# A change to a kernel

A Trainium2 kernel in raw Bass. Each change is traced through the code before it is run; then its result is given, and at the end why.

## The inputs

From the reference program:

~~~python
kernel_name = 'mk_macaron_d1_jaxref_r8_874586'
_drawn_inputs = setup_inputs
def setup_inputs(seed: int=0):
    np.random.seed(seed)
    _w = jnp.asarray
    def _L0_attn_setup():
        import jax, jax.numpy as jnp
        import numpy as np
        B, T, C = (64, 32, 128)
        N_HEAD, HEAD_SIZE, KV_RANK = (16, 64, 128)
        BLOCK_SIZE = 32
        key = jax.random.key(seed)
        ks = jax.random.split(key, 5)
        HD = N_HEAD * HEAD_SIZE
        def init(k, shape):
            fan_in = shape[0]
            bound = 1.0 / np.sqrt(fan_in)
            return jax.random.uniform(k, shape, jnp.float32, -bound, bound)
        return {'x': jax.random.normal(ks[0], (B, T, C), jnp.float32), 'w_kv_down': init(ks[1], (C, KV_RANK)), 'w_kv_up': init(ks[2], (KV_RANK, 2 * HD)), 'w_q': init(ks[3], (C, HD)), 'w_out': init(ks[4], (HD, C))}
    _L0_attn_in = _L0_attn_setup()
    def _L0_ffn_setup():
        import jax, jax.numpy as jnp
        import numpy as np
        D_MODEL = 128
        HIDDEN = 512
        NUM_EXPERTS = 8
        TOP_K = 2
        NUM_SHARED = 2
        def _gelu(x):
            return jax.nn.gelu(x, approximate=False)
        key = jax.random.key(seed)
        ks = jax.random.split(key, 12)
        s = 0.02
        return {'x': jax.random.normal(ks[0], (2, 256, D_MODEL), dtype=jnp.float32), 'rW': jax.random.normal(ks[1], (D_MODEL, NUM_EXPERTS), dtype=jnp.float32) * s, 'rb': jnp.zeros((NUM_EXPERTS,), dtype=jnp.float32), 'W1': jax.random.normal(ks[2], (NUM_EXPERTS, D_MODEL, HIDDEN), dtype=jnp.float32) * s, 'b1': jnp.zeros((NUM_EXPERTS, HIDDEN), dtype=jnp.float32), 'W2': jax.random.normal(ks[3], (NUM_EXPERTS, HIDDEN, D_MODEL), dtype=jnp.float32) * s, 'b2': jnp.zeros((NUM_EXPERTS, D_MODEL), dtype=jnp.float32), 'sW1': jax.random.normal(ks[4], (NUM_SHARED, D_MODEL, HIDDEN), dtype=jnp.float32) * s, 'sb1': jnp.zeros((NUM_SHARED, HIDDEN), dtype=jnp.float32), 'sW2': jax.random.normal(ks[5], (NUM_SHARED, HIDDEN, D_MODEL), dtype=jnp.float32) * s, 'sb2': jnp.zeros((NUM_SHARED, D_MODEL), dtype=jnp.float32)}
    _L0_ffn_in = _L0_ffn_setup()
    _d = {'L0_attn_x': _L0_attn_in['x'], 'L0_attn_w_kv_down': _L0_attn_in['w_kv_down'], 'L0_attn_w_kv_up': _L0_attn_in['w_kv_up'], 'L0_attn_w_q': _L0_attn_in['w_q'], 'L0_attn_w_out': _L0_attn_in['w_out'], 'L0_ffn_rW': _L0_ffn_in['rW'], 'L0_ffn_rb': _L0_ffn_in['rb'], 'L0_ffn_W1': _L0_ffn_in['W1'], 'L0_ffn_b1': _L0_ffn_in['b1'], 'L0_ffn_W2': _L0_ffn_in['W2'], 'L0_ffn_b2': _L0_ffn_in['b2'], 'L0_ffn_sW1': _L0_ffn_in['sW1'], 'L0_ffn_sb1': _L0_ffn_in['sb1'], 'L0_ffn_sW2': _L0_ffn_in['sW2'], 'L0_ffn_sb2': _L0_ffn_in['sb2']}
    _x0 = _d['L0_attn_x']
    _d['L0_attn_x'] = jax.random.normal(jax.random.fold_in(jax.random.key(seed), 1), (1, 2048, 128), dtype=_x0.dtype)
    del _x0
    return _d
def setup_inputs(seed=0):
    import zlib
    import numpy as np
    out = dict(_drawn_inputs(seed))
    spreads = {'L0_ffn_rb': (0.0, 0.1),
     'L0_ffn_b1': (0.0, 0.465),
     'L0_ffn_b2': (0.0, 0.1),
     'L0_ffn_sb1': (0.0, 0.472),
     'L0_ffn_sb2': (0.0, 0.1)}
    factors = {'L0_attn_w_kv_down': 3.661,
     'L0_attn_w_kv_up': 3.688,
     'L0_attn_w_q': 8.0,
     'L0_attn_w_out': 3.715}
    for name, (base, spread) in spreads.items():
        noise = np.random.default_rng([zlib.crc32(name.encode()), seed]).standard_normal(out[name].shape)
        drawn = base * np.exp(spread * noise) if base else spread * noise
        out[name] = jnp.asarray(drawn.astype(out[name].dtype))
    for name, factor in factors.items():
        out[name] = (out[name] * factor).astype(out[name].dtype)
    return out
~~~

## The kernel

This version passes the check below. Parts that the changes do not touch are left out, as marked.

~~~python
from contextlib import ExitStack
import numpy as np
import concourse.bass as bass
from concourse import mybir
F32 = mybir.dt.float32
F32R = mybir.dt.float32r
BF16 = mybir.dt.bfloat16
ALU = mybir.AluOpType
ACT = mybir.ActivationFunctionType
AX = mybir.AxisListType
P = 128
BANK = 512
NEG = -1.0e30
BIG = 3.0e38
EPS = 1e-5
GQ = BANK // P
# ... lines 17 to 20 left out
def macaron_kernel(nc, x, w_kv_down, w_kv_up, w_q, w_out, rW, rb, W1, b1, W2, b2, sW1, sb1, sW2, sb2, out):
    T, C = x.shape[1], x.shape[2]
    TILES = T // P
    GROUPS = T // BANK
    HD = w_q.shape[1]
    DH = 64
    PAIRS = HD // (2 * DH)
    E, _, HID = W1.shape
    S = sW1.shape[0]
    ALL = E + S
    HT = HID // P
    SCALE = float(DH) ** -0.5
    STEPS = head_steps(TILES)
    NS = len(STEPS)
    CHUNKS = max_chunks(TILES)
    NC = len(CHUNKS)
# ... lines 37 to 39 left out
    def unit_ended(n):
        head, s = n // NS, n % NS
        return GROUPS * head + UNIT_LAST.index(s) if s in UNIT_LAST else None
# ... lines 43 to 52 stand in the diff
        def sb(name, shape, dt=F32):
            return ctx.enter_context(nc.sbuf_tensor(name, shape, dt))
        def sem(name):
            return ctx.enter_context(nc.semaphore(name))
        bank = [ctx.enter_context(nc.psum_tensor(f"bank{i}", [P, BANK], F32)) for i in range(8)]
        resid = sb("resid", [P, TILES, P])
        xn = sb("xn", [P, TILES, P])
        latT = xn[:].rearrange("p a c -> p (a c)")
        xnT = sb("xnT", [P, T])
# ... lines 62 to 68 stand in the diff
        b1T = sb("b1T", [P, ALL, HT])
        b2_sb = sb("b2_sb", [E, P])
        sb2_all = sb("sb2_all", [P, S, P])
        rw_sb = sb("rw_sb", [P, E])
        rb_all = sb("rb_all", [P, E])
# ... lines 74 to 83 stand in the diff
        mask_kq = sb("mask_kq", [P, P], BF16)
        wdown = sb("wdown", [P, P])
# ... lines 86 to 98 stand in the diff
        max_lo = sb("max_lo", [TILES, P], F32R)
# ... lines 100 to 124 stand in the diff
        lat_mm, lat_copied = sem("lat_mm"), sem("lat_copied")
# ... lines 126 to 138 stand in the diff
        out_tok = out.rearrange("o (a p) c -> p (o a) c", p=P)
        block = ctx.enter_context(nc.Block())
        @block.sync
        def _(sp):
            sp.dma_start(resid[:], x_tok).then_inc(x_loaded, 16)
            sp.dma_start(rw_sb[:], rW).then_inc(small_loaded, 16)
# ... lines 145 to 160 stand in the diff
                sp.dma_start(wpair[:, 0, :], w_kv_up[:, bass.ds(at, P)]).then_inc(wpair_loaded, 16)
                sp.dma_start(wpair[:, 2, :], w_kv_up[:, bass.ds(at + HD, P)]).then_inc(wpair_loaded, 16)
            def duplicate(h, n):
                lo, hi = HALF[h]
                o_lo, o_hi = OTHER[h]
                sp.wait_ge(hi_ready, PIECES * n + PIECES)
                sp.dma_start(k_hi2[h][o_lo:o_hi, :].bitcast(F32), k_hi2[h][lo:hi, :].bitcast(F32)).then_inc(dup_loaded, 16)
# ... lines 168 to 178 left out
            def pair_body(p, first=False, last=False):
                if first:
                    sp.wait_ge(consts_ready, 1)
                else:
                    sp.wait_ge(op_mm, ROUNDS * (UNITS * p - GROUPS))
                load_wo("A", p)
                if not first:
                    sp.wait_ge(op_mm, ROUNDS * UNITS * p)
                load_wo("B", p)
                if not last:
                    sp.wait_ge(proj_mm, PROJ * p + PROJ)
                    load_wpair(p + 1)
                duplicate("B", 2 * p + 1)
                max_rows("B", 2 * p + 1)
                if not last:
                    duplicate("A", 2 * p + 2)
                    max_rows("A", 2 * p + 2)
            pair_body(0, first=True)
# ... lines 197 to 203 stand in the diff
        def _(pool):
            pool.memset(ident[:], 0.0).then_inc(pool_step, 1)
            pool.memset(mask_qk[:], 0.0).then_inc(pool_step, 1)
            pool.memset(mask_kq[:], 0.0).then_inc(pool_step, 1)
            pool.memset(minus_half[:], -0.5).then_inc(pool_step, 1)
            pool.wait_ge(pool_step, 4)
            pool.affine_select(out=ident[:], in_=ident[:], compare_op=ALU.not_equal, fill=1.0, base=0,
                               pattern=[[-1, P]], channel_multiplier=1).then_inc(pool_step, 1)
            pool.affine_select(out=mask_qk[:], in_=mask_qk[:], compare_op=ALU.is_ge, fill=NEG, base=0,
# ... lines 213 to 230 stand in the diff
            pool.tensor_copy(ident_b[:], ident[:]).then_inc(consts_ready, 1)
# ... lines 232 to 270 stand in the diff
                        y_at = (f * GROUPS + g) * ALL + e
                        act.wait_ge(y_mm, y_at - 2 + 1 + CR_Y)
                        for ht in range(HT):
# ... lines 274 to 279 stand in the diff
                act.wait_ge(lat_mm, g + 1)
                act.activation(latT[:, g * BANK:(g + 1) * BANK], bank[4 + g][:], ACT.Copy).then_inc(lat_copied, 1)
            def round_piece(h, m, src):
                lo, hi = HALF[h]
                dst = (k_hi2, q_both)[m % 2][h]
                act.activation(dst[lo:hi, m // 2 * BANK:(m // 2 + 1) * BANK], src, ACT.Copy).then_inc(hi_ready, 1)
            def stage(pair, k):
                act.wait_ge(proj_mm, PROJ * pair + k + 1)
                if k < PIECES:
                    lo, hi = HALF["A"]
                    round_piece("A", k, bank[6][lo:hi, :])
                    act.activation(qk_stage[:, k % 2, k // 2 * BANK:(k // 2 + 1) * BANK], bank[6][:], ACT.Copy)\
                       .then_inc(staged, 1)
# ... lines 293 to 302 stand in the diff
                act.wait_ge(pv_mm, 2 * NS * p + last_step + 1 + CR_PV)
                if not (first and u < 2):
                    act.wait_ge(op_mm, ROUNDS * (unit - 1))
                act.activation(oT[:, u % 2, :], bank[2 + u % 2][0:DH + 1, :], ACT.Copy).then_inc(oT_copied, 1)
            def pair_body(p, first=False, last=False):
                for n in range(2 * NS):
                    s, head = n % NS, n // NS
                    g, j = STEPS[s]
# ... lines 311 to 318 stand in the diff
                        copy_oT(p, u, first)
                    if head == 0 and s < len(PIECE_SLOTS["A"]):
# ... lines 321 to 331 stand in the diff
                pair_body(p)
            pair_body(PAIRS - 1, last=True)
# ... lines 334 to 336 left out
        def _(dve):
            step = [0]
            def link(ins):
                step[0] += 1
                ins.then_inc(dve_step, 1)
                dve.wait_ge(dve_step, step[0])
            def over_channels(ap):
                return ap.rearrange("p (a o) -> p a o", o=1).broadcast_to([P, TILES, P])
# ... lines 345 to 371 stand in the diff
                rb_b = rb_all[:].rearrange("p (o e) -> p o e", o=1).broadcast_to([P, TILES, E])
                rev_b = rev[:].rearrange("p (o e) -> p o e", o=1).broadcast_to([P, TILES, E])
                link(dve.tensor_tensor(gate[:, G], gates, rb_b, ALU.add))
                for src, best, onehot in ((G, 1, OH1), (G2, 2, OH2)):
# ... lines 376 to 380 left out
                    link(dve.tensor_tensor(gate[:, KEY], gate[:, EQ], rev_b, ALU.mult))
                    link(dve.reduce_max(stat[:, 5, :], gate[:, KEY], axis=AX.X))
# ... lines 383 to 389 stand in the diff
                link(dve.tensor_tensor(stat[:, 2, :], ex, stat[:, 1, :], ALU.mult))
                link(dve.tensor_tensor(gate[:, EQ], gate[:, OH1], over_experts(stat[:, 1, :]), ALU.mult))
# ... lines 392 to 409 stand in the diff
                        y_at = (f * GROUPS + g) * ALL + e
                        dve.wait_ge(y_mm, y_at + 1 + CR_Y)
                        dve.wait_ge(y_added, y_at + CR_YA)
                        for t in range(GQ):
                            part = resid[:, bass.ds(g * GQ + t, 1), :].rearrange("p o c -> p (o c)")
                            weight = 0.5 / S if e >= E else \
                                gate[:, W, bass.ds(g * GQ + t, 1), e:e + 1].rearrange("p o e -> p (o e)")
                            ins = dve.scalar_tensor_tensor(
                                out=part, in0=bank[6 + e % 2][:, t * P:(t + 1) * P], scalar=weight, in1=part,
# ... lines 419 to 424 stand in the diff
            dve.wait_ge(x_loaded, 16)
# ... lines 426 to 457 left out
            def add_out(p, u, r):
                rounds = ROUNDS * (UNITS * p + u) + r
                dve.wait_ge(op_mm, rounds + 1)
                dve.wait_ge(op_added, rounds + CR_OP)
                o = bank[7][:, 0:RT * (C + 1)].rearrange("p (a d) -> p a d", d=C + 1)
                dve.reciprocal(recip[:, r % 2, :], o[:, :, C]).then_inc(recip_done, 1)
                dve.wait_ge(recip_done, rounds + 1)
                for t in range(RT):
                    part = resid[:, u % GROUPS * GQ + r * RT + t, :]
# ... lines 467 to 474 stand in the diff
            split_rows("A", 0, first=True)
            def pair_body(p, first=False, last=False):
                for n in range(2 * NS):
# ... lines 478 to 487 stand in the diff
                        if s == MAX_SLOT[here]:
                            reduce_last(number)
                        if s == ROW_SLOT[here]:
                            split_rows(nxt, number)
                    for r in range(ROUNDS):
                        u = unit_ended(n - COPY_LAG - 1 - r)
                        if u is not None and not (first and u < 0):
                            add_out(p, u, r)
            pair_body(0, first=True)
# ... lines 497 to 502 stand in the diff
            ffn(1)
        @block.tensor
        def _(pe):
            pe.sem_inc(y_mm, CR_Y)
            pe.sem_inc(pv_mm, CR_PV)
            def three_pass(dst, l_hi, l_lo, r_hi, r_lo):
                pe.matmul(dst, l_hi, r_hi, start=True, stop=False)
# ... lines 510 to 551 stand in the diff
                        for ht in range(HT):
                            ins = pe.matmul(bank[6 + e % 2][:, t * P:(t + 1) * P],
                                            hbuf[:, e % 2 * HT + ht, t * P:(t + 1) * P], w2[:, e, ht, :],
                                            start=ht == 0, stop=ht == HT - 1)
                    ins.then_inc(y_mm, 1)
                with pe.Fori(0, GROUPS) as g:
# ... lines 558 to 563 stand in the diff
                            cols = slice(ht * P, (ht + 1) * P)
                            three_pass(bank[ht][:], w1_hi[:, e, cols], w1_lo[:, e, cols], x_hi, x_lo)\
                                .then_inc(h_mm, 1)
# ... lines 567 to 577 stand in the diff
            pe.wait_ge(lat_copied, GROUPS)
            def project(pair, k):
                if k == 0:
# ... lines 581 to 586 stand in the diff
                              start=True, stop=True).then_inc(proj_mm, 1)
# ... lines 588 to 593 left out
            def max_chunk(h, n, c):
# ... lines 595 to 602 left out
                if diagonal:
                    ins = pe.matmul(dst[:, width - P:width], ident_b[:], mask_qk[:], start=False, stop=True)
                ins.then_inc(mx_mm, 1)
            def max_transpose(h, n):
# ... lines 607 to 612 stand in the diff
            for c in range(NC):
                max_chunk("A", 0, c)
            max_transpose("A", 0)
            def scores(p, n):
# ... lines 617 to 635 left out
                ins.then_inc(st_mm, 1)
            def weigh(p, n):
                head, s = n // NS, n % NS
                g, j = STEPS[s]
                at = max(GQ * g, j)
                u = GROUPS * head + g
# ... lines 642 to 655 stand in the diff
                pe.wait_ge(op_added, ROUNDS * unit + r + CR_OP)
# ... lines 657 to 664 left out
            def pair_body(p, first=False, last=False):
                for n in range(2 * NS):
                    s, head = n % NS, n // NS
                    here, nxt = "AB"[head], "BA"[head]
                    number = 2 * p + 1 + head
                    scores(p, n)
                    if not (last and head == 1):
                        if head == 1 and s < PROJ:
                            project(p + 1, s)
                        if s == CHUNK_FROM[here]:
                            pe.wait_ge(hi_ready, PIECES * (number + 1))
                        for c in range(2 * (s - CHUNK_FROM[here]), 2 * (s - CHUNK_FROM[here]) + 2):
                            if 0 <= c < NC:
# ... lines 678 to 685 stand in the diff
                            out_project(p, u, r)
            pair_body(0, first=True)
# ... lines 688 to 694 stand in the diff
_INS = ["L0_attn_x", "L0_attn_w_kv_down", "L0_attn_w_kv_up", "L0_attn_w_q", "L0_attn_w_out", "L0_ffn_rW",
# ... lines 696 to 711 left out
~~~

## The check

Each version is built for the chip and then run in the instruction-level simulator with its race detector on. The run must end, and the outputs must be finite and agree with the reference within bounds. A version can fail by a data race, a semaphore race, a deadlock, NaN or inf, wrong values, a read of memory that it has not written, or a refusal by the build. The simulator fills memory that was never written with NaN and refuses most reads of bytes that still belong to an earlier tile.

## Change 1, to the kernel above

~~~diff
--- before.py
+++ after.py
@@ -43,10 +43,13 @@
     PIECES = 2 * (T // BANK)
     PIECE_SLOTS = {"A": [[2 * i, 2 * i + 1] for i in range(PIECES // 2)], "B": [[i] for i in range(PIECES)]}
     PROJ = PIECES + T // BANK
+    V_SLOTS = [6, 8]
+    V_STEPS = T // BANK + len(V_SLOTS)
     CHUNK_FROM = {"A": 5, "B": 9}
     MAX_SLOT = {k: v + NC // 2 for k, v in CHUNK_FROM.items()}
     ROW_SLOT = {k: v + 1 for k, v in MAX_SLOT.items()}
-    COPY_LAG = 2
+    WEIGH_LAG = 2
+    COPY_LAG = WEIGH_LAG + 1
     ROUNDS = 2
     RT = GQ // ROUNDS
     with ExitStack() as ctx:
@@ -62,7 +65,6 @@
         xnT_hi = sb("xnT_hi", [P, T], F32R)
         xnT_lo = sb("xnT_lo", [P, T], F32R)
         qk_stage = sb("qk_stage", [P, 2, T])
-        w1_rest = sb("w1_rest", [P, TILES, P])
         w1_hi = sb("w1_hi", [P, ALL, HID], F32R)
         w1_lo = sb("w1_lo", [P, ALL, HID], F32R)
         w2 = sb("w2", [P, ALL, HT, P])
@@ -74,10 +76,13 @@
         hbuf = sb("hbuf", [P, 2 * HT, BANK])
         b1_rows = hbuf[0:ALL * HT, 2 * HT - 1, 0:P]
         stat = sb("stat", [P, 6, TILES])
+        bn = sb("bn", [P, TILES, 6])
+        mean_var = sb("mean_var", [P, TILES, 2])
         gate = sb("gate", [P, 7, TILES, E])
         rev = sb("rev", [P, E])
         wT = latT[0:E, :]
         minus_half = sb("minus_half", [P, TILES])
+        euler = sb("euler", [P, TILES])
         ident = sb("ident", [P, P])
         ident_b = sb("ident_b", [P, P], BF16)
         mask_qk = sb("mask_qk", [P, P], BF16)
@@ -86,13 +91,24 @@
         wpair = sb("wpair", [P, 3, P])
         wo_sum = {h: sb(f"wo_sum_{h}", [DH + 1, C + 1]) for h in "AB"}
         q_both = {"A": xnT_hi, "B": sb("q_both_B", [P, T], F32R)}
-        q_hi_m = {h: sb(f"q_hi_m_{h}", [DH + 2, T], F32R) for h in "AB"}
+        w1_hi_flat, w1_lo_flat = (w[:].rearrange("p e h -> p (e h)") for w in (w1_hi, w1_lo))
+        V1 = TILES * (DH + 1)
+        def by_tile(ap):
+            return ap.rearrange("p (a d) -> p a d", d=DH + 1)
+        q_hi_m = {"A": w1_hi_flat[0:DH + 2, 0:T],
+                  "B": sb("q_hi_m_B", [DH + 2, T], F32R)}
+        prob_hi = w1_hi_flat[:, T:2 * T].rearrange("p (r c) -> p r c", c=BANK)
+        prob_lo = w1_hi_flat[:, 2 * T:2 * T + 2 * BANK].rearrange("p (r c) -> p r c", c=BANK)
         k_hi2 = {"A": xnT_lo, "B": sb("k_hi2_B", [P, T], F32R)}
-        k_lo_1 = {h: sb(f"k_lo_1_{h}", [DH + 2, T], F32R) for h in "AB"}
-        v_one = {h: sb(f"v_one_{h}", [P, TILES, DH + 1]) for h in "AB"}
-        v_stage = hbuf[:, 6:8, :].rearrange("p a (b d) -> p (a b) d", d=DH)
-        prob = hbuf[:, 0:4, :]
-        oT = hbuf[0:DH + 1, 4:6, :]
+        k_lo_1 = {"A": w1_lo_flat[0:DH + 2, 0:T],
+                  "B": sb("k_lo_1_B", [DH + 2, T], F32R)}
+        v_hi_one = {"A": by_tile(w1_lo_flat[:, T:T + V1]),
+                    "B": sb("v_hi_one_B", [P, TILES, DH + 1], F32R)}
+        v_lo_0 = {"A": by_tile(w1_lo_flat[:, T + V1:T + 2 * V1]),
+                  "B": sb("v_lo_0_B", [P, TILES, DH + 1], F32R)}
+        v_stage = hbuf[:, 4:6, :].rearrange("p a (b d) -> p (a b) d", d=DH)
+        prob = hbuf[:, 0:2, :]
+        oT = hbuf[0:DH + 1, 2:4, :]
         max_part = sb("max_part", [P, TILES, GROUPS])
         max_q = sb("max_q", [P, TILES])
         max_hi = sb("max_hi", [TILES, P], F32R)
@@ -100,25 +116,29 @@
         recip = sb("recip", [P, 2, RT])
         HALF = {"A": (0, DH), "B": (DH, P)}
         OTHER = {"A": (DH, P), "B": (0, DH)}
+        SLOTS = 2 * T // HID
         def w1_raw(e):
-            if e < 2 * T // HID:
-                return qk_stage[:].rearrange("p a t -> p (a t)")[:, e * HID:(e + 1) * HID]
-            e -= 2 * T // HID
-            return w1_rest[:].rearrange("p a t -> p (a t)")[:, e * HID:(e + 1) * HID]
+            slot = e % SLOTS
+            return qk_stage[:].rearrange("p a t -> p (a t)")[:, slot * HID:(slot + 1) * HID]
+        def w1_raw_loads(f, e):
+            per_ffn = len([i for i in range(ALL) if i % SLOTS == e % SLOTS])
+            return f * per_ffn + e // SLOTS + 1
         def max_bank(h, use):
             return bank[4 + ("AB".index(h) * MU + use) % 2]
         x_loaded, small_loaded, out_stored = sem("x_loaded"), sem("small_loaded"), sem("out_stored")
-        w1_loaded = sem("w1_loaded")
-        w2_loaded = sem("w2_loaded")
-        pool_passed = sem("pool_passed")
+        w1_loaded = [sem(f"w1_loaded_{i}") for i in range(SLOTS)]
+        w2_loaded = [sem(f"w2_loaded_{e}") for e in range(ALL)]
         pool_step, consts_ready = sem("pool_step"), sem("consts_ready")
         dve_step = sem("dve_step")
         var_ready, rstd_ready, xn_ready = sem("var_ready"), sem("rstd_ready"), sem("xn_ready")
         xnT_mm, xnT_copied, xnT_split = sem("xnT_mm"), sem("xnT_copied"), sem("xnT_split")
+        xnT_rounded, prob_split, v_lo_ready = sem("xnT_rounded"), sem("prob_split"), sem("v_lo_ready")
+        v_hi_ready, head_A_tiles = sem("v_hi_ready"), sem("head_A_tiles")
         w1_hi_ready, w1_lo_ready = sem("w1_hi_ready"), sem("w1_lo_ready")
         gate_mm, gap_ready, gap_exp = sem("gate_mm"), sem("gap_ready"), sem("gap_exp")
         gate_ready, wT_mm, wT_copied, bias_mm = sem("gate_ready"), sem("wT_mm"), sem("wT_copied"), sem("bias_mm")
         b1_mm, b1T_ready = sem("b1_mm"), sem("b1T_ready")
+        bn_done = sem("bn_done")
         bias_read, rows_split, recip_done = (
             sem("bias_read"), sem("rows_split"), sem("recip_done"))
         h_mm, gelu_done, y_mm, y_added = sem("h_mm"), sem("gelu_done"), sem("y_mm"), sem("y_added")
@@ -126,13 +146,13 @@
         wpair_loaded = sem("wpair_loaded")
         wo_loaded = {h: sem(f"wo_loaded_{h}") for h in "AB"}
         proj_mm, staged = sem("proj_mm"), sem("staged")
-        hi_ready, v_ready, lo_ready, dup_loaded = sem("hi_ready"), sem("v_ready"), sem("lo_ready"), sem("dup_loaded")
+        hi_ready, lo_ready, dup_loaded = sem("hi_ready"), sem("lo_ready"), sem("dup_loaded")
         mx_mm, mx_read, max_ready = sem("mx_mm"), sem("mx_read"), sem("max_ready")
         rows_ready, rows_loaded = sem("rows_ready"), sem("rows_loaded")
         st_mm, exp_done, pv_mm, oT_copied = sem("st_mm"), sem("exp_done"), sem("pv_mm"), sem("oT_copied")
         op_mm, op_added = sem("op_mm"), sem("op_added")
         CR_GELU, CR_Y, CR_YA = HT, 2, 2
-        CR_ST, CR_PV, CR_O, CR_MX, CR_OP = 2, 4, 2, 2, 1
+        CR_ST, CR_PV, CR_O, CR_MX, CR_OP, CR_PS = 2, 4, 2, 2, 1, 2
         UNITS = 2 * GROUPS
         resid_flat = resid[:].rearrange("p a c -> p (a c)")
         x_tok = x.rearrange("o (a p) c -> p (o a) c", p=P)
@@ -145,16 +165,20 @@
             sp.dma_start(rb_all[:], rb.rearrange("(a e) -> a e", a=1).broadcast_to([P, E])).then_inc(small_loaded, 16)
             sp.dma_start(b1_rows[0:E * HT, :], b1.rearrange("e (h p) -> (e h) p", p=P)).then_inc(small_loaded, 16)
             sp.dma_start(b1_rows[E * HT:ALL * HT, :], sb1.rearrange("e (h p) -> (e h) p", p=P)).then_inc(small_loaded, 16)
-            for e in range(ALL):
-                src = W1[e] if e < E else sW1[e - E]
-                sp.dma_start(w1_raw(e), src).then_inc(w1_loaded, 16)
+            def load_w1(f, experts):
+                for e in experts:
+                    if e >= SLOTS:
+                        sp.wait_ge(w1_lo_ready, f * ALL + e - SLOTS + 1)
+                    sp.dma_start(w1_raw(e), W1[e] if e < E else sW1[e - E]).then_inc(w1_loaded[e % SLOTS], 16)
+            load_w1(0, range(SLOTS))
             for s in range(S):
                 sp.dma_start(sb2_all[:, s, :], sb2[s:s + 1, :].broadcast_to([P, P])).then_inc(small_loaded, 16)
             sp.dma_start(b2_sb[:], b2).then_inc(small_loaded, 16)
             sp.dma_start(wdown[:], w_kv_down).then_inc(small_loaded, 16)
             for e in range(ALL):
                 src = W2[e] if e < E else sW2[e - E]
-                sp.dma_start(w2[:, e, :, :], src.rearrange("(h p) d -> p h d", p=P)).then_inc(w2_loaded, 16)
+                sp.dma_start(w2[:, e, :, :], src.rearrange("(h p) d -> p h d", p=P)).then_inc(w2_loaded[e], 16)
+            load_w1(0, range(SLOTS, ALL))
             def load_wpair(pair):
                 at = pair * P
                 sp.dma_start(wpair[:, 1, :], w_q[:, bass.ds(at, P)]).then_inc(wpair_loaded, 16)
@@ -197,7 +221,10 @@
             with sp.Fori(1, PAIRS - 1) as p:
                 pair_body(p)
             pair_body(PAIRS - 1, last=True)
-            sp.wait_ge(y_added, CR_YA + 2 * GROUPS * ALL)
+            sp.wait_ge(lo_ready, PIECES * 2 * PAIRS)
+            sp.wait_ge(hi_ready, PIECES * 2 * PAIRS)
+            load_w1(1, range(ALL))
+            sp.wait_ge(bias_read, 2 * GROUPS)
             sp.dma_start(out_tok, resid[:]).then_inc(out_stored, 16)
             sp.wait_ge(out_stored, 16)
         @block.gpsimd
@@ -213,18 +240,20 @@
                                pattern=[[-1, P]], channel_multiplier=1).then_inc(pool_step, 1)
             pool.affine_select(out=mask_kq[:], in_=mask_kq[:], compare_op=ALU.is_ge, fill=NEG, base=0,
                                pattern=[[1, P]], channel_multiplier=-1).then_inc(pool_step, 1)
-            pool.wait_ge(pool_step, 7)
-            for h in "AB":
-                pool.memset(k_lo_1[h][DH:DH + 2, :].bitcast(F32), -1.0).then_inc(pool_step, 1)
-                pool.wait_ge(pool_step, 8 + 3 * "AB".index(h))
-                pool.memset(v_one[h][:, :, DH:DH + 1], 1.0).then_inc(pool_step, 1)
-                pool.wait_ge(pool_step, 9 + 3 * "AB".index(h))
+            pool.memset(euler[:], float(np.e)).then_inc(pool_step, 1)
+            pool.wait_ge(pool_step, 8)
+            def surroundings(h, done, signal):
+                for n, (tile, value) in enumerate(((k_lo_1[h][DH:DH + 2, :], -1.0),
+                                                   (v_hi_one[h][:, :, DH:DH + 1], 1.0),
+                                                   (v_lo_0[h][:, :, DH:DH + 1], 0.0))):
+                    pool.memset(tile.bitcast(F32), value).then_inc(signal, 1)
+                    pool.wait_ge(signal, done + n + 1)
+            surroundings("B", 8, pool_step)
+            for n, h in enumerate("AB"):
                 pool.memset(wo_sum[h][:], 0.0).then_inc(pool_step, 1)
-                pool.wait_ge(pool_step, 10 + 3 * "AB".index(h))
-            pool.wait_ge(pool_step, 13)
-            for h in "AB":
+                pool.wait_ge(pool_step, 12 + 2 * n)
                 pool.memset(wo_sum[h][DH:DH + 1, C:C + 1], 1.0).then_inc(pool_step, 1)
-            pool.wait_ge(pool_step, 15)
+                pool.wait_ge(pool_step, 13 + 2 * n)
             for e in range(E):
                 pool.memset(rev[:, e:e + 1], float(E - e)).then_inc(pool_step, 1)
             pool.wait_ge(pool_step, 15 + E)
@@ -232,39 +261,46 @@
             def rstd(norm):
                 pool.wait_ge(var_ready, norm + 1)
                 pool.tensor_tensor(stat[:, 4, :], stat[:, 3, :], minus_half[:], ALU.pow).then_inc(rstd_ready, 1)
+            def second_choice(f):
+                pool.wait_ge(gap_ready, f + 1)
+                pool.tensor_tensor(stat[:, 4, :], euler[:], stat[:, 0, :], ALU.pow).then_inc(gap_exp, 1)
+            def split_w1(f, e):
+                pool.wait_ge(w1_loaded[e % SLOTS], 16 * w1_raw_loads(f, e))
+                pool.tensor_copy(w1_hi[:, e, :], w1_raw(e)).then_inc(w1_hi_ready, 1)
+                pool.wait_ge(w1_hi_ready, f * ALL + e + 1)
+                pool.tensor_tensor(w1_lo[:, e, :], w1_raw(e), w1_hi[:, e, :].bitcast(F32), ALU.subtract)\
+                    .then_inc(w1_lo_ready, 1)
             rstd(0)
+            for e in range(ALL):
+                split_w1(0, e)
+                if e == 1:
+                    second_choice(0)
             rstd(1)
-            def pair_body(p):
-                pool.wait_ge(st_mm, 2 * NS * p + 1)
-                pool.wait_ge(pv_mm, 2 * NS * p + CR_PV)
-                pool.wait_ge(staged, PROJ * p + PROJ)
-                pool.sem_inc(pool_passed, 1)
-                pool.tensor_copy(v_one["B"][:, :, 0:DH], v_stage).then_inc(v_ready, 1)
-                pool.wait_ge(v_ready, p + 1)
-                pool.sem_inc(pool_passed, 1)
-            with pool.Fori(0, PAIRS) as p:
-                pair_body(p)
+            pool.wait_ge(lat_mm, GROUPS)
+            surroundings("A", 0, head_A_tiles)
+            pool.wait_ge(pv_mm, 2 * NS * (PAIRS - 1) + NS + CR_PV)
+            for e in range(T // HID):
+                split_w1(1, e)
+            pool.wait_ge(pv_mm, 2 * NS * PAIRS + CR_PV)
             rstd(2)
+            for e in range(T // HID, ALL):
+                split_w1(1, e)
+                if e == T // HID:
+                    second_choice(1)
         @block.scalar
         def _(act):
             act.sem_inc(gelu_done, CR_GELU)
             act.sem_inc(exp_done, CR_ST)
             act.sem_inc(oT_copied, CR_O)
-            def copy_xnT(norm):
+            def copy_xnT(norm, rounded=False):
                 for g in range(GROUPS):
+                    cols = slice(g * BANK, (g + 1) * BANK)
                     act.wait_ge(xnT_mm, GROUPS * norm + g + 1)
-                    act.activation(xnT[:, g * BANK:(g + 1) * BANK], bank[g][:], ACT.Copy).then_inc(xnT_copied, 1)
+                    act.activation(xnT[:, cols], bank[g][:], ACT.Copy).then_inc(xnT_copied, 1)
+                    if rounded:
+                        act.activation(xnT_hi[:, cols], bank[g][:], ACT.Copy).then_inc(xnT_rounded, 1)
             def ffn(f):
-                copy_xnT(2 * f)
-                if f == 0:
-                    for e in range(ALL):
-                        act.wait_ge(w1_loaded, 16 * ALL)
-                        act.activation(w1_hi[:, e, :], w1_raw(e), ACT.Copy).then_inc(w1_hi_ready, 1)
-                act.wait_ge(gap_ready, f + 1)
-                act.activation(gate[:, 4, :, 0], stat[:, 0, :], ACT.Exp).then_inc(gap_exp, 1)
-                for g in range(GROUPS):
-                    act.wait_ge(wT_mm, GROUPS * f + g + 1)
-                    act.activation(wT[:, g * BANK:(g + 1) * BANK], bank[g][0:E, :], ACT.Copy).then_inc(wT_copied, 1)
+                copy_xnT(2 * f, rounded=True)
                 act.wait_ge(b1T_ready, 1)
                 with act.Fori(0, GROUPS) as g:
                     for e in range(ALL):
@@ -274,6 +310,9 @@
                             act.wait_ge(h_mm, y_at * HT + ht + 1)
                             act.activation(hbuf[:, e % 2 * HT + ht, :], bank[ht][:], ACT.Gelu,
                                            bias=b1T[:, e, ht:ht + 1]).then_inc(gelu_done, 1)
+                for g in range(GROUPS):
+                    act.wait_ge(wT_mm, GROUPS * f + g + 1)
+                    act.activation(wT[:, g * BANK:(g + 1) * BANK], bank[g][0:E, :], ACT.Copy).then_inc(wT_copied, 1)
             ffn(0)
             copy_xnT(1)
             for g in range(GROUPS):
@@ -293,10 +332,14 @@
                 else:
                     tiles = slice(GQ * (k - PIECES), GQ * (k - PIECES) + GQ)
                     v = bank[6][:].rearrange("p (a d) -> p a d", a=GQ)
-                    act.activation(v_one["A"][:, tiles, 0:DH], v[:, :, 0:DH], ACT.Copy)
+                    act.activation(v_hi_one["A"][:, tiles, 0:DH], v[:, :, 0:DH], ACT.Copy).then_inc(v_hi_ready, 1)
                     act.activation(v_stage[:, tiles, :], v[:, :, DH:P], ACT.Copy).then_inc(staged, 1)
+            act.wait_ge(xnT_split, 1)
             for k in range(PROJ):
                 stage(0, k)
+            def round_v(p, half):
+                tiles = slice(half * TILES // 2, (half + 1) * TILES // 2)
+                act.activation(v_hi_one["B"][:, tiles, 0:DH], v_stage[:, tiles, :], ACT.Copy).then_inc(v_hi_ready, 1)
             def copy_oT(p, u, first=False):
                 unit = UNITS * p + u
                 last_step = NS * (u // GROUPS) + UNIT_LAST[u % GROUPS]
@@ -311,8 +354,10 @@
                     at = max(GQ * g, j)
                     width = (GQ * g + GQ - at) * P
                     act.wait_ge(st_mm, 2 * NS * p + n + 1)
-                    act.wait_ge(pv_mm, 2 * NS * p + n + 1)
-                    act.activation(prob[:, n % 4, 0:width], bank[n % 2][:, 0:width], ACT.Exp, scale=SCALE)\
+                    act.wait_ge(prob_split, 2 * NS * p + n - 2 + 1 + CR_PS)
+                    act.activation(prob[:, n % 2, 0:width], bank[n % 2][:, 0:width], ACT.Exp, scale=SCALE)
+                    act.wait_ge(pv_mm, 2 * NS * p + n - 4 + 1 + CR_PV)
+                    act.activation(prob_hi[:, n % 4, 0:width], bank[n % 2][:, 0:width], ACT.Exp, scale=SCALE)\
                        .then_inc(exp_done, 1)
                     u = unit_ended(n - COPY_LAG)
                     if u is not None and not (first and u < 0):
@@ -321,11 +366,15 @@
                         for m in PIECE_SLOTS["A"][s]:
                             lo, hi = HALF["B"]
                             round_piece("B", m, qk_stage[lo:hi, m % 2, m // 2 * BANK:(m // 2 + 1) * BANK])
+                    if head == 0 and s in V_SLOTS:
+                        if s == V_SLOTS[0]:
+                            act.wait_ge(pv_mm, 2 * NS * p + CR_PV)
+                        round_v(p, V_SLOTS.index(s))
                     if head == 1 and s < PROJ and not last:
                         if s == 0:
                             act.wait_ge(lo_ready, PIECES * (2 * p + 2))
                         if s == PIECES:
-                            act.wait_ge(v_ready, p + 1)
+                            act.wait_ge(v_lo_ready, V_STEPS * p + V_STEPS)
                         stage(p + 1, s)
             pair_body(0, first=True)
             with act.Fori(1, PAIRS - 1) as p:
@@ -345,27 +394,30 @@
             def over_experts(ap):
                 return ap.rearrange("p (a o) -> p a o", o=1).broadcast_to([P, TILES, E])
             def norm(n):
-                link(dve.reduce_sum(stat[:, 1, :], resid[:], axis=AX.X))
-                link(dve.tensor_scalar(stat[:, 2, :], stat[:, 1, :], 1.0 / C, None, ALU.mult))
-                link(dve.tensor_tensor(xn[:], resid[:], over_channels(stat[:, 2, :]), ALU.subtract))
-                square = xnT[:].rearrange("p (a c) -> p a c", c=P)
-                link(dve.tensor_tensor(square, xn[:], xn[:], ALU.mult))
-                link(dve.reduce_sum(stat[:, 1, :], square, axis=AX.X))
-                dve.tensor_scalar(stat[:, 3, :], stat[:, 1, :], 1.0 / C, EPS, ALU.mult, ALU.add).then_inc(var_ready, 1)
+                for t in range(TILES):
+                    dve.bn_stats(bn[:, t, :], resid[:, t, :]).then_inc(bn_done, 1)
+                for t in range(TILES):
+                    dve.wait_ge(bn_done, TILES * n + t + 1)
+                    ins = dve.bn_aggr(mean_var[:, t, :], bn[:, t, :])
+                link(ins)
+                dve.tensor_scalar(stat[:, 3, :], mean_var[:, :, 1], EPS, None, ALU.add).then_inc(var_ready, 1)
                 dve.wait_ge(rstd_ready, n + 1)
-                dve.tensor_tensor(xn[:], xn[:], over_channels(stat[:, 4, :]), ALU.mult).then_inc(xn_ready, 1)
-            def split_xnT(n):
-                dve.wait_ge(xnT_copied, GROUPS * (n + 1))
-                link(dve.tensor_copy(xnT_hi[:], xnT[:]))
-                dve.tensor_tensor(xnT_lo[:], xnT[:], xnT_hi[:].bitcast(F32), ALU.subtract).then_inc(xnT_split, 1)
+                for t in range(TILES):
+                    ins = dve.tensor_scalar(xn[:, t, :], resid[:, t, :], mean_var[:, t, 0:1], stat[:, 4, t:t + 1],
+                                            ALU.subtract, ALU.mult)
+                    if t % GQ == GQ - 1:
+                        ins.then_inc(xn_ready, 1)
             def ffn(f):
                 norm(2 * f)
-                split_xnT(2 * f)
+                for g in range(GROUPS):
+                    cols = slice(g * BANK, (g + 1) * BANK)
+                    dve.wait_ge(xnT_copied, GROUPS * 2 * f + g + 1)
+                    dve.wait_ge(xnT_rounded, GROUPS * f + g + 1)
+                    ins = dve.tensor_tensor(xnT_lo[:, cols], xnT[:, cols], xnT_hi[:, cols].bitcast(F32), ALU.subtract)
+                ins.then_inc(xnT_split, 1)
                 if f == 0:
-                    for e in range(ALL):
-                        dve.wait_ge(w1_hi_ready, e + 1)
-                        dve.tensor_tensor(w1_lo[:, e, :], w1_raw(e), w1_hi[:, e, :].bitcast(F32), ALU.subtract)\
-                           .then_inc(w1_lo_ready, 1)
+                    dve.wait_ge(b1_mm, 1)
+                    dve.tensor_copy(b1T[:].rearrange("p e h -> p (e h)"), bank[5][:, 0:ALL * HT]).then_inc(b1T_ready, 1)
                 G, EQ, KEY, OH1, G2, OH2, W = range(7)
                 dve.wait_ge(gate_mm, f + 1)
                 gates = bank[4][:, 0:TILES * E].rearrange("p (a e) -> p a e", e=E)
@@ -383,7 +435,7 @@
                     link(dve.tensor_tensor(gate[:, onehot], gate[:, KEY], over_experts(stat[:, 5, :]), ALU.is_equal))
                 dve.tensor_tensor(stat[:, 0, :], stat[:, 2, :], stat[:, 1, :], ALU.subtract).then_inc(gap_ready, 1)
                 dve.wait_ge(gap_exp, f + 1)
-                ex = gate[:, G2, :, 0]
+                ex = stat[:, 4, :]
                 link(dve.tensor_scalar(stat[:, 3, :], ex, 1.0, None, ALU.add))
                 link(dve.reciprocal(stat[:, 5, :], stat[:, 3, :]))
                 link(dve.tensor_scalar(stat[:, 1, :], stat[:, 5, :], 0.5, None, ALU.mult))
@@ -392,18 +444,11 @@
                 link(dve.tensor_tensor(gate[:, KEY], gate[:, OH2], over_experts(stat[:, 2, :]), ALU.mult))
                 dve.tensor_tensor(gate[:, W], gate[:, EQ], gate[:, KEY], ALU.add).then_inc(gate_ready, 1)
                 if f == 0:
-                    dve.wait_ge(b1_mm, 1)
-                    dve.tensor_copy(b1T[:].rearrange("p e h -> p (e h)"), bank[5][:, 0:ALL * HT]).then_inc(b1T_ready, 1)
                     dve.wait_ge(small_loaded, 16 * (6 + S))
                     link(dve.tensor_tensor(sb2_all[:, 0, :], sb2_all[:, 0, :], sb2_all[:, 1, :], ALU.add))
                 shared = sb2_all[:, 0:1, :].broadcast_to([P, TILES, P])
                 link(dve.scalar_tensor_tensor(out=resid[:], in0=shared, scalar=0.5 / S, in1=resid[:],
                                               op0=ALU.mult, op1=ALU.add))
-                for g in range(GROUPS):
-                    dve.wait_ge(bias_mm, GROUPS * f + g + 1)
-                    part = resid_flat[:, g * BANK:(g + 1) * BANK]
-                    dve.tensor_tensor(part, bank[6 + g % 2][:], part, ALU.add).then_inc(bias_read, 1)
-                dve.wait_ge(bias_read, GROUPS * (f + 1))
                 dve.wait_ge(gate_ready, f + 1)
                 with dve.Fori(0, GROUPS) as g:
                     for e in range(ALL):
@@ -419,6 +464,12 @@
                                 op0=ALU.mult, op1=ALU.add)
                         ins.then_inc(y_added, 1)
                 dve.wait_ge(y_added, (f + 1) * GROUPS * ALL + CR_YA)
+                for g in range(GROUPS):
+                    dve.wait_ge(bias_mm, GROUPS * f + g + 1)
+                    part = resid_flat[:, g * BANK:(g + 1) * BANK]
+                    dve.tensor_tensor(part, bank[4 + g][:], part, ALU.add).then_inc(bias_read, 1)
+                dve.wait_ge(bias_read, GROUPS * (f + 1))
+            dve.sem_inc(prob_split, CR_PS)
             dve.sem_inc(y_added, CR_YA)
             dve.sem_inc(mx_read, CR_MX)
             dve.sem_inc(op_added, CR_OP)
@@ -467,8 +518,29 @@
                     ins = dve.scalar_tensor_tensor(out=part, in0=o[:, t, 0:C], scalar=recip[:, r % 2, t:t + 1],
                                                    in1=part, op0=ALU.mult, op1=ALU.add)
                 ins.then_inc(op_added, 1)
+            def split_v_A(pair, i):
+                tiles = slice(GQ * i, GQ * i + GQ)
+                v = bank[6][:].rearrange("p (a d) -> p a d", a=GQ)[:, :, 0:DH]
+                dve.wait_ge(v_hi_ready, V_STEPS * pair + i + 1)
+                dve.wait_ge(staged, PROJ * pair + PIECES + i + 1)
+                dve.tensor_tensor(v_lo_0["A"][:, tiles, 0:DH], v, v_hi_one["A"][:, tiles, 0:DH].bitcast(F32),
+                                  ALU.subtract).then_inc(v_lo_ready, 1)
+            def split_v_B(p, half):
+                tiles = slice(half * TILES // 2, (half + 1) * TILES // 2)
+                dve.wait_ge(v_hi_ready, V_STEPS * p + GROUPS + half + 1)
+                dve.tensor_tensor(v_lo_0["B"][:, tiles, 0:DH], v_stage[:, tiles, :],
+                                  v_hi_one["B"][:, tiles, 0:DH].bitcast(F32), ALU.subtract).then_inc(v_lo_ready, 1)
+            def split_prob(p, n):
+                g, j = STEPS[n % NS]
+                width = (GQ * g + GQ - max(GQ * g, j)) * P
+                dve.wait_ge(exp_done, 2 * NS * p + n + 1 + CR_ST)
+                dve.wait_ge(pv_mm, 2 * NS * p + n - 2 + 1 + CR_PV)
+                dve.tensor_tensor(prob_lo[:, n % 2, 0:width], prob[:, n % 2, 0:width],
+                                  prob_hi[:, n % 4, 0:width].bitcast(F32), ALU.subtract).then_inc(prob_split, 1)
             for m in range(PIECES):
                 split_lo("A", 0, m, 0)
+            for i in range(GROUPS):
+                split_v_A(0, i)
             for c in range(NC):
                 reduce_chunk("A", 0, c)
             reduce_last(0)
@@ -478,10 +550,16 @@
                     s, head = n % NS, n // NS
                     here, nxt = "AB"[head], "BA"[head]
                     number = 2 * p + 1 + head
+                    if not (first and n == 0):
+                        split_prob(p, n - 1)
+                    if head == 0 and s in V_SLOTS:
+                        split_v_B(p, V_SLOTS.index(s))
                     if not (last and head == 1):
                         if s < len(PIECE_SLOTS[here]):
                             for m in PIECE_SLOTS[here][s]:
                                 split_lo(nxt, number, m, p + head)
+                        if head == 1 and PIECES <= s < PROJ:
+                            split_v_A(p + 1, s - PIECES)
                         for c in range(2 * (s - CHUNK_FROM[here]), 2 * (s - CHUNK_FROM[here]) + 2):
                             if 0 <= c < NC:
                                 reduce_chunk(nxt, number, c)
@@ -497,6 +575,7 @@
             with dve.Fori(1, PAIRS - 1) as p:
                 pair_body(p)
             pair_body(PAIRS - 1, last=True)
+            split_prob(PAIRS, -1)
             for r in range(ROUNDS):
                 add_out(PAIRS, -1, r)
             dve.wait_ge(op_added, ROUNDS * UNITS * PAIRS + CR_OP)
@@ -510,42 +589,26 @@
                 pe.matmul(dst, l_hi, r_lo, start=False, stop=False)
                 return pe.matmul(dst, l_lo, r_hi, start=False, stop=True)
             def transpose_xn(n):
-                pe.wait_ge(xn_ready, n + 1)
                 for g in range(GROUPS):
+                    pe.wait_ge(xn_ready, GROUPS * n + g + 1)
                     for t in range(GQ):
                         ins = pe.transpose(bank[g][:, t * P:(t + 1) * P], xn[:, g * GQ + t, :], ident[:])
                     ins.then_inc(xnT_mm, 1)
             def ffn(f):
                 transpose_xn(2 * f)
-                pe.wait_ge(xnT_copied, GROUPS * (2 * f + 1))
                 if f == 0:
                     pe.wait_ge(small_loaded, 16 * (6 + S))
                     pe.transpose(bank[5][:, 0:ALL * HT], b1_rows, ident[0:ALL * HT, 0:ALL * HT]).then_inc(b1_mm, 1)
                 for t in range(TILES):
+                    if t % GQ == 0:
+                        pe.wait_ge(xnT_copied, GROUPS * 2 * f + t // GQ + 1)
                     ins = pe.matmul(bank[4][:, t * E:(t + 1) * E], xnT[:, t * P:(t + 1) * P], rw_sb[:],
                                     start=True, stop=True)
                 ins.then_inc(gate_mm, 1)
-                pe.wait_ge(gate_ready, f + 1)
-                for g in range(GROUPS):
-                    for t in range(GQ):
-                        ins = pe.transpose(bank[g][0:E, t * P:(t + 1) * P], gate[:, 6, g * GQ + t, :], ident[:])
-                    ins.then_inc(wT_mm, 1)
-                pe.wait_ge(wT_copied, GROUPS * (f + 1))
-                for g in range(GROUPS):
-                    if g >= 2:
-                        pe.wait_ge(bias_read, GROUPS * f + g - 1)
-                    for t in range(GQ):
-                        tile = g * GQ + t
-                        ins = pe.matmul(bank[6 + g % 2][:, t * P:(t + 1) * P], wT[:, tile * P:(tile + 1) * P],
-                                        b2_sb[:], start=True, stop=True)
-                    ins.then_inc(bias_mm, 1)
-                pe.wait_ge(bias_read, GROUPS * (f + 1))
                 pe.wait_ge(xnT_split, f + 1)
-                if f == 0:
-                    pe.wait_ge(w1_lo_ready, ALL)
-                    pe.wait_ge(w2_loaded, 16 * ALL)
                 def second_layer(g, e):
                     y_at = (f * GROUPS + g) * ALL + e
+                    pe.wait_ge(w2_loaded[e], 16)
                     pe.wait_ge(gelu_done, y_at * HT + HT + CR_GELU)
                     pe.wait_ge(y_added, y_at - 2 + 1 + CR_YA)
                     for t in range(GQ):
@@ -558,6 +621,7 @@
                     x_hi = xnT_hi[:, bass.ds(g * BANK, BANK)]
                     x_lo = xnT_lo[:, bass.ds(g * BANK, BANK)]
                     for e in range(ALL):
+                        pe.wait_ge(w1_lo_ready, f * ALL + e + 1)
                         for ht in range(HT):
                             at = ((f * GROUPS + g) * ALL + e) * HT + ht
                             pe.wait_ge(gelu_done, at - HT + 1 + CR_GELU)
@@ -567,11 +631,26 @@
                         if e >= 1:
                             second_layer(g, e - 1)
                     second_layer(g, ALL - 1)
+                pe.wait_ge(gate_ready, f + 1)
+                pe.wait_ge(gelu_done, (f + 1) * GROUPS * ALL * HT + CR_GELU)
+                for g in range(GROUPS):
+                    for t in range(GQ):
+                        ins = pe.transpose(bank[g][0:E, t * P:(t + 1) * P], gate[:, 6, g * GQ + t, :], ident[:])
+                    ins.then_inc(wT_mm, 1)
+                for g in range(GROUPS):
+                    pe.wait_ge(wT_copied, GROUPS * f + g + 1)
+                    if g == 2:
+                        pe.wait_ge(y_added, (f + 1) * GROUPS * ALL + CR_YA)
+                    for t in range(GQ):
+                        tile = g * GQ + t
+                        ins = pe.matmul(bank[4 + g][:, t * P:(t + 1) * P], wT[:, tile * P:(tile + 1) * P],
+                                        b2_sb[:], start=True, stop=True)
+                    ins.then_inc(bias_mm, 1)
             pe.wait_ge(consts_ready, 1)
             ffn(0)
             transpose_xn(1)
             pe.wait_ge(xnT_copied, 2 * GROUPS)
-            pe.wait_ge(y_added, GROUPS * ALL + CR_YA)
+            pe.wait_ge(bias_read, GROUPS)
             for g in range(GROUPS):
                 pe.matmul(bank[4 + g][:], wdown[:], xnT[:, g * BANK:(g + 1) * BANK], start=True, stop=True)\
                   .then_inc(lat_mm, 1)
@@ -581,6 +660,8 @@
                     pe.wait_ge(wpair_loaded, 48 * pair + 48)
                 if not (k == 0 and isinstance(pair, int) and pair == 0):
                     pe.wait_ge(staged, PROJ * pair + k)
+                    if k > PIECES:
+                        pe.wait_ge(v_lo_ready, V_STEPS * pair + k - PIECES)
                 if k < PIECES:
                     src = latT if k % 2 == 0 else xnT
                     pe.matmul(bank[6][:], wpair[:, k % 2, :], src[:, k // 2 * BANK:(k // 2 + 1) * BANK],
@@ -607,6 +688,7 @@
                 pe.wait_ge(max_ready, n + 1)
                 pe.wait_ge(mx_read, MU * n + NC - 2 + 1 + CR_MX)
                 pe.transpose(max_bank(h, NC)[0:TILES, 0:P], max_q[:], ident[:]).then_inc(mx_mm, 1)
+            pe.wait_ge(head_A_tiles, 3)
             for k in range(PROJ):
                 project(0, k)
             pe.wait_ge(hi_ready, PIECES)
@@ -642,14 +724,17 @@
                 if j == 0:
                     pe.wait_ge(oT_copied, UNITS * p + u - 2 + 1 + CR_O)
                 if s == 0:
-                    if head % 2 == 1:
-                        pe.wait_ge(v_ready, p + 1)
-                    else:
-                        pe.wait_ge(staged, PROJ * p + PROJ)
-                pe.wait_ge(exp_done, 2 * NS * p + n + 1 + CR_ST)
-                pe.matmul(bank[2 + u % 2][0:DH + 1, (at - GQ * g) * P:BANK], v_one["AB"[head % 2]][:, j, :],
-                          prob[:, n % 4, 0:(GQ * g + GQ - at) * P],
-                          start=j == 0, stop=j == GQ * g + GQ - 1).then_inc(pv_mm, 1)
+                    done = GROUPS if head % 2 == 0 else V_STEPS
+                    pe.wait_ge(v_lo_ready, V_STEPS * p + done)
+                pe.wait_ge(prob_split, 2 * NS * p + n + 1 + CR_PS)
+                h = "AB"[head % 2]
+                cols = slice(0, (GQ * g + GQ - at) * P)
+                dst = bank[2 + u % 2][0:DH + 1, (at - GQ * g) * P:BANK]
+                hi, lo = v_hi_one[h][:, j, :], v_lo_0[h][:, j, :]
+                pe.matmul(dst, hi, prob_hi[:, n % 4, cols], start=j == 0, stop=False)
+                pe.matmul(dst, lo, prob_hi[:, n % 4, cols], start=False, stop=False)
+                pe.matmul(dst, hi, prob_lo[:, n % 2, cols], start=False,
+                          stop=j == GQ * g + GQ - 1).then_inc(pv_mm, 1)
             def out_project(p, u, r):
                 unit = UNITS * p + u
                 pe.wait_ge(oT_copied, unit + 1 + CR_O)
@@ -678,8 +763,8 @@
                                 max_chunk(nxt, number, c)
                         if s == ROW_SLOT[here]:
                             max_transpose(nxt, number)
-                    if not (first and n == 0):
-                        weigh(p, n - 1)
+                    if not (first and n < WEIGH_LAG):
+                        weigh(p, n - WEIGH_LAG)
                     for r in range(ROUNDS):
                         u = unit_ended(n - COPY_LAG - 1 - r)
                         if u is not None and not (first and u < 0):
@@ -688,7 +773,8 @@
             with pe.Fori(1, PAIRS - 1) as p:
                 pair_body(p)
             pair_body(PAIRS - 1, last=True)
-            weigh(PAIRS, -1)
+            for n in range(-WEIGH_LAG, 0):
+                weigh(PAIRS, n)
             for r in range(ROUNDS):
                 out_project(PAIRS, -1, r)
             ffn(1)
~~~

### Trace

1. Hunks in order.
- Constants: `V_SLOTS`, `V_STEPS`=4+2=6, `WEIGH_LAG`=2, `COPY_LAG`=3.
- Buffers: `w1_rest` goes. `bn`, `mean_var`, `euler` come. `q_hi_m["A"]`, `prob_hi`, `prob_lo` lie in `w1_hi`; `k_lo_1["A"]`, `v_hi_one["A"]`, `v_lo_0["A"]` in `w1_lo`. `v_stage`, `prob`, `oT` move inside `hbuf`.
- Semaphores: `w1_loaded` per slot, `w2_loaded` per expert, plus `xnT_rounded`, `prob_split`, `v_lo_ready`, `v_hi_ready`, `head_A_tiles`, `bn_done`. `v_ready` and `pool_passed` go.
- sync: W1 loads through 8 slots of `qk_stage`, reloaded for ffn(1); the output waits on `bias_read`.
- gpsimd: W1 splitting, the exponential by pow, memsets of A tiles.
- scalar: rounded xnT, second exp, `round_v`, later wT copy.
- vector: bn_stats norm, splits of V and prob, bias add last.
- tensor: bias matmuls last into banks 4-7, three PV matmuls, lag 2.

2. Aliased extents. T=2048, ALL*HID=5120 columns. In `w1_hi`: q 0:2048, prob_hi 2048:4096, prob_lo 4096:5120. In `w1_lo`: k 0:2048, V1=16*65=1040, so 2048:3088 and 3088:4128. All disjoint and inside. `hbuf`: prob 0:2, oT 2:4, v_stage 4:6 (1024=16*64). Removing `w1_rest` and the A copies outweighs the additions, so space shrinks.

3. Pool counts. Four memsets and three selects give 7; euler gives 8, matching `wait_ge(pool_step, 8)`. B surroundings reach 11, `wo_sum` waits are 12,13,14,15, then `15 + E`. They agree.

4. Can a W1 slot be overwritten or its wait met early? SLOTS=8. Expert 8 waits `w1_lo_ready` 1, set by the pool after its last read of slot 0; pool then waits 16*(0+1+1)=32. For f=1, e=0: 2+0+1=3, 48; e=2: 1+0+1=2, 32; e=8: 4, 64. The e=8 load in f=1 waits 11, the first pool increment of that round. A later DMA on a slot is issued only after the earlier count was consumed.

5. Does reloading `qk_stage` for f=1 run over attention data? SP waits `lo_ready` 128 and `hi_ready` 128, every piece of 16 heads. The last staging by scalar feeds those very readers, so it is complete.

6. Who initialises the A tiles, and do they clobber W1? `surroundings("A", 0, head_A_tiles)` follows `wait_ge(lat_mm, GROUPS)`, and the lat matmuls follow all ffn(0) matmuls on TensorE, which complete in program order per the Trainium skill's TensorE page. PE waits `head_A_tiles` 3 before `project(0)`, so scalar and vector writes there, gated by `proj_mm`, come later. Scalar also waits `xnT_split` 1 before overwriting `xnT_hi`.

7. W1 return for f=1. Pool waits pv_mm 80*7+40+4=604: head A of pair 7 is finished, and experts 0-3 cover exactly columns 0:2048, the A q/k tiles. Experts 4-9 wait 644, all PV done; PV needed `prob_split`, so vector reads of prob_hi are done too. `second_choice(1)` sits after e=4; gap_ready needs only `gate_mm`, which PE issues before its W1 wait. No cycle. In f=0 it sits after e=1, likewise.

8. stat row 4 is shared by rstd and the exponential. Pool overwrites it after `gap_ready`; vector has by then passed `xnT_copied`, which depends on `xn_ready`. `rstd(1)` waits `var_ready` 2, after `ex` was read. Closed.

9. Norm: bn_done waits are 16n+t+1, last 48. `link(ins)` orders the final aggregate before `mean_var` is read. bn_stats takes 128 elements and writes 6; aggregate writes 2. xn_ready adds 4 per norm; PE waits 4n+g+1.

10. First-layer matmuls overwrite banks 0-3, which scalar reads twice. `xnT_split` requires all `xnT_rounded`, so both reads are over. xnT itself is overwritten in norm 1 only after PE passed the same wait.

11. Bias at the end. PE waits gelu_done (f+1)*160+4 before reusing banks 0-3; each wT group waits its own `wT_copied`. Bank 4 held gates and bank 5 held b1, both read before `gate_ready`. Banks 6 and 7 wait for y_added 40+2 (f=0). wT lies over xn, whose transposes are past. Vector waits bias_read before norm 1 overwrites it. lat matmuls wait bias_read 4. The output waits 8.

12. V counts. Scalar `v_hi_ready`: pair 0 A 1..4, B 5,6 at s=6,8, next A 7..10. Vector expects 6p+i+1 and 6p+4+half+1: match. Bank 6: `split_v_A` waits `staged` so it follows both scalar reads; `project` k=9 waits staged and v_lo 6p+1. For k=0 of the next pair, the last V read was covered by `weigh` s=0 waiting 6p+4 earlier in PE order.

13. V overwrites. At n=48 scalar stages A; its own PV wait for step 44 is past, so head A (steps to 39) is finished. `round_v` waits pv_mm 80p+4, all the preceding pair. v_stage reuse waits v_lo 6p+6.

14. Probability buffers. prob n%2 waits prob_split n-2+1+2; prob_hi n%4 waits PV n-4; prob_lo n%2 waits PV n-2. First trip n=0: thresholds 1, 1, 3 against credits 2, 4, 4. Middle n=48: PV 44 is issued by PE at iteration 46. Last n=79: `split_prob(PAIRS,-1)` targets slots 3 and 1, equal to 79%4 and 79%2.

15. Do the new lags deadlock? Scalar at n copies step n-3; PE issued it at n-1; its split was vector iteration n-2, its exp scalar iteration n-3. out_project takes n-4-r, after the scalar copy of n-1. k=9 at PE 49 waits vector 48, which needs PV 45 (PE 47) and scalar 48. Progress exists. Tail weighs -2 and -1; only the unit ending at step -1 remains, provided units run one after another. The step table is left out.

16. Legality: float32r PV operands have 65 columns per tile with element-aligned strides. Their writers are scalar, vector or a float32 memset view, as with existing tiles. The Trainium skill does not say that an odd stationary width is barred. GpSimd touches only SBUF. Vector `split_v_A` has one PSUM input.

17. Nothing traced stays open except hidden lines. The riskiest new access is the pool's early rewrite of `w1_hi`/`w1_lo` over attention tiles, closed by `pool.wait_ge(pv_mm, 2 * NS * (PAIRS - 1) + NS + CR_PV)` and the 644 wait. The forecast is a pass.

Verdict before the run: it passes the check (chance of passing: 80 in 100).

### Result

The version passed the check.

## Why change 1 passed

A near version failed with a data race:

~~~text
PsumBankConflict: PSUM bank conflict (core 0): DVE READ(bank6) and the earlier Activation READ(bank6) both use PSUM bank 6, partitions 0-31, and nothing orders them: the earlier instruction is Activation instruction #198 and engine DVE is only synchronized with Activation instructions through #197.
Prior Instruction I-644 : ACT Activation out=[dt.float32@hbuf_set+2048:[[4096, 128], [1, 256]]] in=[dt.float32@bank6_set+64:[[512, 128], [128, 4], [1, 64]], 0, 1, 0] func=ActivationFunctionType.Copy  update:S[staged]++1
[cut]
~~~

From that version to this one:

~~~diff
--- before.py
+++ after.py
@@ -523,4 +523,5 @@
                 v = bank[6][:].rearrange("p (a d) -> p a d", a=GQ)[:, :, 0:DH]
                 dve.wait_ge(v_hi_ready, V_STEPS * pair + i + 1)
+                dve.wait_ge(staged, PROJ * pair + PIECES + i + 1)
                 dve.tensor_tensor(v_lo_0["A"][:, tiles, 0:DH], v, v_hi_one["A"][:, tiles, 0:DH].bitcast(F32),
                                   ALU.subtract).then_inc(v_lo_ready, 1)
@@ -688,4 +689,5 @@
                 pe.wait_ge(mx_read, MU * n + NC - 2 + 1 + CR_MX)
                 pe.transpose(max_bank(h, NC)[0:TILES, 0:P], max_q[:], ident[:]).then_inc(mx_mm, 1)
+            pe.wait_ge(head_A_tiles, 3)
             for k in range(PROJ):
                 project(0, k)
~~~

The tightest place is bank 6 while head A's V is staged. `stage` reads the bank twice on ScalarE: first into `v_hi_one["A"]`, with `.then_inc(v_hi_ready, 1)`, then into `v_stage`, with `.then_inc(staged, 1)`. `split_v_A` reads the same bank on VectorE.

In the near version it waited only for `v_hi_ready`, the first copy. The message shows exactly that: VectorE is synchronized through Activation #197, and the unordered #198 is a Copy from bank6 that updates `staged`. Its output at `hbuf_set+2048` is the start of `v_stage`, so this is tile group 0.

The added `dve.wait_ge(staged, PROJ * pair + PIECES + i + 1)` orders the pair. For pair 0, i=0 it asks for 12*0+8+0+1 = 9: eight piece stagings and the first V staging. For pair 1, i=0 it asks for 21.

On the other side, `project` waits for both `staged` and `v_lo_ready` before k=9 rewrites the bank, so TensorE follows both readers.

The deciding rule is in the message and in the Trainium skill's PSUM page: two engines may not use one bank and quadrant at once, two reads included. The page measured ScalarE-read against VectorE-read raising `PSUM_COLLISION`, with mostly wrong read data. This kernel on a chip: not run.

The trace in hindsight. Step 12 covers the reported pair: it saw that `split_v_A` "waits `staged` so it follows both scalar reads", one of the two lines the near version lacked; step 6 covers the other, PE's wait for `head_A_tiles` 3. Recounted: NS 40, PROJ 12, V_STEPS 6, Pool thresholds 604 and 644, `lo_ready` 128 and `bn_done` 48 all hold. 

Step 15 rests in part on the step table, which is left out, as it says itself. Step 16 left the 65-column float32r operand open on the skill's silence; the build and simulator accepted it, which settles nothing about the chip. The pass also settles, for the checker, the doubt over the early rewrite of `w1_hi` and `w1_lo` in step 7.

To carry over. When a change adds a second engine's read of a PSUM bank that another engine reads more than once, check that its wait covers the last of those reads, not only the one that produces its operand.
